# A change to a kernel

A Trainium2 kernel in raw Bass. Each change is traced through the code before it is run; then its result is given, and at the end why.

## The inputs

The reference program's inputs, by name, type and shape:

~~~text
L0_attn_hidden_states: float32 [16, 256, 128]
L0_attn_Wq: float32 [128, 1024]
L0_attn_Wkv: float32 [128, 2048]
L0_attn_Wo: float32 [1024, 128]
L0_attn_bo: float32 [128]
L0_ffn_signatures_raw: float32 [64, 128]
L0_ffn_knot_values: float32 [8]
L0_ffn_temperature: float32 [1]
L0_ffn_compress_w1: float32 [128, 32]
L0_ffn_compress_b1: float32 [32]
L0_ffn_compress_w2: float32 [32, 2]
L0_ffn_compress_b2: float32 [2]
L0_ffn_spline_w1: float32 [64, 2, 16]
L0_ffn_spline_b1: float32 [64, 16]
L0_ffn_spline_w2: float32 [64, 16, 1]
L0_ffn_spline_b2: float32 [64, 1]
L0_ffn_directions: float32 [64, 128]
L0_ffn_norm_gamma: float32 [128]
L0_ffn_norm_beta: float32 [128]
L0_ffn_output_scale: float32 [1]
L1_attn_wq_lin: float32 [128, 128]
L1_attn_bq_lin: float32 [128]
L1_attn_wk_lin: float32 [128, 128]
L1_attn_bk_lin: float32 [128]
L1_attn_wv_lin: float32 [128, 128]
L1_attn_bv_lin: float32 [128]
L1_attn_wq_loc: float32 [128, 128]
L1_attn_bq_loc: float32 [128]
L1_attn_wk_loc: float32 [128, 128]
L1_attn_bk_loc: float32 [128]
L1_attn_wv_loc: float32 [128, 128]
L1_attn_bv_loc: float32 [128]
L1_attn_wo: float32 [128, 128]
L1_attn_bo: float32 [128]
L1_attn_wg1: float32 [384, 128]
L1_attn_bg1: float32 [128]
L1_attn_wg2: float32 [128, 128]
L1_attn_bg2: float32 [128]
L1_attn_rel_bias: float32 [129, 16]
L1_attn_ln_g: float32 [128]
L1_attn_ln_b: float32 [128]
L1_ffn_ln_g: float32 [128]
L1_ffn_ln_b: float32 [128]
L1_ffn_Wq: float32 [128, 1024]
L1_ffn_Wk: float32 [128, 1024]
L1_ffn_Wv: float32 [128, 1024]
L1_ffn_q_scale: float32 [16, 1, 64]
L1_ffn_k_scale: float32 [16, 1, 64]
L1_ffn_Wo: float32 [1024, 128]
L1_ffn_gate_w: float32 [128, 8]
L1_ffn_gate_b: float32 [8]
L1_ffn_w1: float32 [8, 128, 512]
L1_ffn_b1: float32 [8, 512]
L1_ffn_w2: float32 [8, 512, 128]
L1_ffn_b2: float32 [8, 128]
~~~

## The kernel

This version passes the check below. Parts that the changes do not touch are left out, as marked.

~~~python
import concourse.bass as bass
from concourse import mybir
from collections import namedtuple
from contextlib import ExitStack
F32 = mybir.dt.float32
BF16 = mybir.dt.bfloat16
ALU = mybir.AluOpType
ACT = mybir.ActivationFunctionType
AX = mybir.AxisListType.X
NB, S, D = 16, 256, 128
P = 128
NT = S // P
NP = 2
TT = NP * NT
TOK = NP * S
NH, DH = 16, 64
NC = NH * DH // P
CL, TPC, KN = 8, 8, 8
TILES = CL * TPC
GRID, COMP = 16, 32
WH, WD = 16, 8
QT = 64
HALF = 32
KEY0 = [0, 32, 96, 128]
NE, FF = 8, 512
FC = FF // P
EPS = 1e-5
NEG = -1e30
CAUSAL_FILL = -1e9
TBL = 2 * GRID + GRID + GRID + 1 + D
COLS = {}
ROWS = {}
def _place(table, names):
    at = 0
    for name, n in names:
        table[name] = (at, n)
        at += n
    return at
N_COLS = _place(COLS, [("l1_g", 1), ("l1_b", 1), ("bq_lin", 1), ("bq_loc", 1), ("bk_loc", 1), ("bv_loc", 1),
                       ("bg1", 1), ("bg2", 1), ("f_g", 1), ("f_b", 1), ("cb1", 1), ("oscale", 1), ("temp", 1),
                       ("qs", NC), ("ks", NC), ("b1", NE * FC), ("headmask", WH)])
N_ROWS = _place(ROWS, [("bo0", D), ("gamma", D), ("beta", D), ("bk_lin", D), ("bv_lin", D), ("bo1", D),
                       ("f_g", D), ("f_b", D), ("gate_b", NE), ("knots", KN), ("jlo", KN - 1), ("jhi", KN - 1),
                       ("first", 8)])
ORDER = {
# ... lines 46 to 79 left out
    ("last", "scalar"):
        "000001000011001101100111011001111110001100111111100000001111000011110000111100001111000011110000"
        "11110000111100001111000000000000000000000000000000000000000",
    ("first", "gpsimd"):
        "000010011010101101000111001110101000000000",
    ("both", "gpsimd"):
        "000110101110110001100111001110011010111111111111100110101010101001101011001010011010000011000",
    ("last", "gpsimd"):
        "000101101101110011001010101101001101010100101100000",
    ("both", "sync"):
        "1111111011",
}
KINDS = ["first", "both", "both", "last"]
def merged(order, *programs):
    for program in programs:
        next(program, None)
    for n in order or "0" * 9999:
        next(programs[int(n)], None)
def whole_net(nc, d):
    ctx = ExitStack()
    with ctx:
        def sb(name, shape, dt=F32):
            return ctx.enter_context(nc.sbuf_tensor(name, shape, dt))
        def sem(name):
            return ctx.enter_context(nc.semaphore(name))
# ... lines 105 to 107 left out
        ident_bf = sb("ident_bf", [P, P], BF16)
        causal = sb("causal", [P, 2 * P])
        W0 = sb("W0", [P, 2, NH * DH])
        wv0 = sb("wv0", [P, NH * DH])
# ... lines 112 to 124 left out
        WB = 3
# ... lines 126 to 128 left out
        b2 = sb("b2", [NE, D])
        half_neg = sb("half_neg", [P, 32])
        half_bg2 = sb("half_bg2", [P, 1])
        inv_t = sb("inv_t", [P, 1])
# ... lines 133 to 138 left out
        GQ = sb("GQ", [P, NH, S])
# ... lines 140 to 147 left out
        ET0 = sb("ET0", [P, 4, 2, S])
        QK0 = GQ[:, :, :].rearrange("p (c a) n -> p c a n", a=2)
        qlinT = ET0[:, 0, :, :].rearrange("p a n -> p (a n)")
        q_e = ET0[:, 1, :, :].rearrange("p a n -> p (a n)")
        linT, winT = qlinT, q_e
        nm0 = sb("nm0", [P, NH, NT])
        rs0 = sb("rs0", [P, NH, NT])
        ri0 = sb("ri0", [P, NH, NT])
        y1 = sb("y1", [P, TT, D])
        x1 = sb("x1", [P, TT, D])
        x2 = sb("x2", [P, TT, D])
        xn = sb("xn", [P, TT, D])
        x3 = sb("x3", [P, TT, D])
        xn3 = sb("xn3", [P, TT, D])
        fT = sb("fT", [P, TOK])
        lin = fT[:, :].rearrange("p (t n) -> p t n", t=TT)
        den = sb("den", [P, TT])
        hT = sb("hT", [P, TOK])
        st1 = sb("st1", [P, TT, 6])
        mv1 = sb("mv1", [P, TT, 2])
        ve1 = sb("ve1", [P, 2, TT])
        rstd1 = sb("rstd1", [P, 2, TT])
        gel = sb("gel", [COMP + 1, TOK])
        comp = sb("comp", [P, TT, 2])
        ec = sb("ec", [P, TT * 8])
        el = sb("el", [P, TT * 8])
        gates = sb("gates", [P, TT, 8])
        gmax = sb("gmax", [P, TT])
        hot_c = sb("hot_c", [P, TT, 8])
        hot_l = sb("hot_l", [P, TT, 8])
        sel = sb("sel", [P, TT, TPC])
        mag = sb("mag", [P, TT])
        fx = sb("fx", [P, TT * 8])
        picked = sb("picked", [P, TT * 8, 3])
        spare = GQ[:, :, :].rearrange("p h n -> p (h n)")
        used = [0]
        def part(n):
            used[0] += n
            return spare[:, used[0] - n:used[0]]
# ... lines 187 to 200 left out
        VW = sb("VW", [P, NP, 4, WH, WD + 1])
        nmw = sb("nmw", [P, 4, 4])
        rsw = sb("rsw", [P, NP, 8 * 4])
        win = sb("win", [P, NT, D])
        xh = sb("xh", [P, TT, D])
        xn2 = sb("xn2", [P, TT, D])
        yo = xn2
        h2T = sb("h2T", [P, TOK])
        QK = sb("QK", [P, 2, NC, S])
        hid = QK[:, :, :, :].rearrange("p a (f b) n -> p a f (b n)", f=FC)
        OT2 = QK[:, 0, :, :]
        V2 = sb("V2", [P, NT, NH * DH])
        work2 = sb("work2", [P, 3072])
        sqn = work2[:, 0:2048].rearrange("p (a h n) -> p a h n", a=4, h=8)
        E2 = work2[:, 0:1536].rearrange("p (a n) -> p a n", a=4)
        ET2 = work2[:, 1536:3072].rearrange("p (a n) -> p a n", a=4)
        ss = sb("ss", [P, 8, 8])
        rn = sb("rn", [P, 8, 8])
        nm2 = sb("nm2", [P, NH, NT])
        rs2 = sb("rs2", [P, NH, NT])
        ri2 = sb("ri2", [P, NH, NT])
        st2 = sb("st2", [P, TT, 6])
        mv2 = sb("mv2", [P, TT, 2])
        ve2 = sb("ve2", [P, 1, TT])
        rstd2 = sb("rstd2", [P, 1, TT])
        gl = sb("gl", [P, TT, NE])
        gm = sb("gm", [P, TT])
        gs = sb("gs", [P, TT])
        gateT = sb("gateT", [NE, TOK])
        acc = sb("acc", [P, TT, D])
        QK0_b = QK[:, :, :, :].rearrange("p a c n -> p (a c n)").rearrange("p (c a n) -> p c a n", a=2, n=S)
        OT0_b = QK0_b[:, :, 0, :]
        E0_b = work2[:, 0:2048].rearrange("p (h t n) -> p h t n", h=4, t=NT)
        ET0_b = wbuf[:, 0:2048].rearrange("p (h t n) -> p h t n", h=4, t=NT)
        QK_b = GQ[:, :, :].rearrange("p (a c) n -> p a c n", a=2)
        OT2_b = QK_b[:, 0, :, :]
        E0_all = E0[:, :, :, :].rearrange("p h t n -> p (h t n)")
        sqn_b = E0_all.rearrange("p (a h n) -> p a h n", a=4, h=8)
        E2_b = E0_all[:, 0:1536].rearrange("p (a n) -> p a n", a=4)
        ET2_b = ET0[:, :, :, :].rearrange("p h t n -> p (h t n)")[:, 0:1536].rearrange("p (a n) -> p a n", a=4)
        ss_b = sb("ss_b", [P, 8, 8])
        rn_b = sb("rn_b", [P, 8, 8])
        wqT = spare[0:DH, 0:NH * P].rearrange("p (h n) -> p h n", h=NH)
        wkT = spare[0:DH, NH * P:2 * NH * P].rearrange("p (h n) -> p h n", h=NH)
        ps = ctx.enter_context(nc.psum_tensor("ps", [P, 8, 512], F32))
        bank1 = [ps[:, n, :] for n in range(4)]
        bank2 = [ps[:, 4 + n, :] for n in range(4)]
        def col(name, n=0, w=1):
            at = COLS[name][0] + n
            return cols[:, at:at + w]
        def row(name):
            at, n = ROWS[name]
            return rows[:, at:at + n]
        def row_t(name):
            at, n = ROWS[name]
            return rows[:, at:at + n].unsqueeze(1).broadcast_to((P, TT, n))
        def tri(ap, a):
            return ap.rearrange("p (a n) -> p a n", a=a)
        w_low = sem("w_low")
# ... lines 260 to 268 left out
        HB = NH // 2
# ... lines 270 to 280 left out
        A_BANK = [bank1[0], bank1[1], bank1[3], bank2[3]]
        SETUP_POOL, SETUP_DVE = 6, 25
        def setup_sync(sp):
            for dst, src in low_loads:
                sp.dma_start(dst, src).then_inc(w_low, 16)
            for dst, src in high_loads:
                sp.dma_start(dst, src).then_inc(w_high, 16)
            for dst, src in cols_loads:
                sp.dma_start(dst, src).then_inc(w_cols, 16)
            for dst, src in v_loads:
                sp.dma_start(dst, src).then_inc(w_v, 16)
            for dst, src in rows_loads:
                sp.dma_start(dst, src).then_inc(w_rows, 16)
            for dst, src in rest_loads:
                sp.dma_start(dst, src).then_inc(w_rest, 16)
        def setup_pe(pe):
            pe.wait_ge(w_low, 16 * len(low_loads))
            for u in range(4):
                if u == 2:
                    pe.wait_ge(w_high, 16 * len(high_loads))
                for j in range(HB):
                    last = nc.tensor.transpose(A_BANK[u][:, j * DH:(j + 1) * DH],
                                               (wqT, wkT)[u % 2][:, HB * (u // 2) + j, :], ident[0:DH, 0:DH])
                last.then_inc(a_ready, 1)
        def setup_act(act):
            for u in range(4):
                act.wait_ge(a_ready, u + 1)
                nc.scalar.activation(W0[:, u % 2, (u // 2) * 512:(u // 2 + 1) * 512], A_BANK[u], ACT.Copy,
                                     scale=(DH ** -0.5, 1.0)[u % 2]).then_inc(a_copied, 1)
            act.wait_ge(w_cols, 16 * len(cols_loads))
        def setup_pool_consts(pool):
            for n, (ap, value) in enumerate(((half_neg[:, :], -0.5), (vlin1[:, :, 1, :], 1.0), (gel[COMP:COMP + 1, :], 1.0),
                                             (VW[:, :, :, :, WD], 1.0), (causal[:, :], 0.0))):
                nc.gpsimd.memset(ap, value).then_inc(setup_pool, 1)
                pool.wait_ge(setup_pool, n + 1)
            nc.gpsimd.affine_select(out=causal[:, P:2 * P], in_=causal[:, P:2 * P], compare_op=ALU.is_ge, fill=CAUSAL_FILL,
                                    base=0, pattern=[[-1, P]], channel_multiplier=1).then_inc(setup_pool, 1)
            pool.wait_ge(w_rows, 16 * len(rows_loads))
        class SetupLink:
            n = 0
            def __call__(self, dve, ins):
                self.n += 1
                ins.then_inc(setup_dve, 1)
                dve.wait_ge(setup_dve, self.n)
        setup_link = SetupLink()
        def setup_cols(dve):
            link = setup_link
            dve.wait_ge(w_cols, 16 * len(cols_loads))
            link(dve, nc.vector.tensor_scalar(half_bg2[:, :], col("bg2"), 0.5, None, ALU.mult))
            link(dve, nc.vector.tensor_scalar(inv_t[:, :], col("temp"), 1e-6, None, ALU.add))
            link(dve, nc.vector.reciprocal(inv_t[:, :], inv_t[:, :]))
# ... lines 332 to 338 left out
            link(dve, nc.vector.tensor_scalar(low, sig, -0.3, None, ALU.is_lt))
            link(dve, nc.vector.tensor_tensor(q, q, low, ALU.subtract))
            link(dve, nc.vector.tensor_tensor(q, q, sig, ALU.subtract))
            link(dve, nc.vector.tensor_tensor(sig, sig, q, ALU.add))
            by = sig.rearrange("p (c t) -> p t c", c=CL)
# ... lines 344 to 348 left out
            link(dve, nc.vector.tensor_scalar(total, total, 0.0, None, ALU.is_gt))
            link(dve, nc.vector.tensor_tensor(router[:, 0:CL], total, neg, ALU.subtract))
        def setup_rows(dve):
            link = setup_link
            dve.wait_ge(w_rows, 16 * len(rows_loads))
            dve.wait_ge(w_low, 16 * len(low_loads))
            k = row("knots")
            link(dve, nc.vector.tensor_copy(ident_bf[:, :], ident[:, :]))
            link(dve, nc.vector.tensor_copy(knot_tab[:, 0, :], k[:, 0:KN - 1]))
            link(dve, nc.vector.tensor_tensor(knot_tab[:, 1, :], k[:, 1:KN], k[:, 0:KN - 1], ALU.subtract))
            link(dve, nc.vector.tensor_copy(knot_tab[:, 2, :], row("jlo")))
            assert link.n == SETUP_DVE
# ... lines 361 to 364 left out
            x1_ready x1tr x1T_ready route_ready gelu_ready compress_ready comp_ready sc_copied exp_c sel_ready exp_l
            hot_ready hot_tr hotT_ready got_ready x2_ready x2b_ready xn_ready xn_tr hT_ready
            lin_qk lin_v q_exp k_exp klin_raw qlin_ready klin_ready vlin_ready kv_done kv_copied lin_done lin_ready lin_tr linT_ready
            loc_q loc_k qloc_ready kloc_ready qm_ready vm_ready vm_proj
            w_sc w_add w_max w_exp w_sum w_tr w_et w_av w_scaled win_tr winT_ready
            g1_done g1_ready g2_done g_tanh mixed o1_done x3_ready
            x3_taken dve2 acc_ready ve2_ready rstd2_ready tr2 hT2_ready
            o2_ready o2_tr o2T_ready gate_done gl_ready gexp_done gate_ready gate_tr gateT_ready
            hid_done hid_ready out_done out_used y_ready y_stored w_e0 w_e1 w_e2 pre_proj pre_copied
        """.split()
        names += [name + half for half in "12" for name in """
            proj proj_act proj_dve v_proj v_act v_dve qk_proj sq sq_sum ss rn qn qk_tr q_copied k_copied
            sc max exp ri norm w_trn et_act et_dve av ot wo_done
        """.split()]
        s = {name: sem(name) for name in names}
        COUNT = {}
        COUNT.update(dict.fromkeys("""
            dve1
        """.split(), (61, 61, 61, 0)))
        COUNT.update(dict.fromkeys("""
            exp1 exp2
        """.split(), (32, 64, 64, 32)))
        COUNT.update(dict.fromkeys("""
            x_next
        """.split(), (32, 32, 0, 0)))
        COUNT.update(dict.fromkeys("""
            ri1 norm1 w_trn1 ri2 norm2 w_trn2
        """.split(), (16, 32, 32, 16)))
        COUNT.update(dict.fromkeys("""
            max1
        """.split(), (16, 32, 32, 16)))
        COUNT.update(dict.fromkeys("""
            max2
        """.split(), (16, 32, 32, 16)))
        COUNT.update(dict.fromkeys("""
            w_sc w_add w_max w_exp w_tr w_et w_av
        """.split(), (16, 16, 16, 0)))
# ... lines 402 to 435 left out
        """.split(), (1, 1, 1, 0)))
        COUNT.update(dict.fromkeys("""
            w_e0 w_e1
        """.split(), (0, 96, 96, 96)))
        COUNT.update(dict.fromkeys("""
            w_e2
        """.split(), (0, 64, 64, 64)))
        COUNT.update(dict.fromkeys("""
            hid_done hid_ready
        """.split(), (0, 32, 32, 32)))
        COUNT.update(dict.fromkeys("""
            y_stored
        """.split(), (0, 16, 16, 16)))
        COUNT.update(dict.fromkeys("""
            qk_proj2 sq2 sq_sum2 ss2 rn2 qn2 qk_tr2
        """.split(), (0, 16, 16, 8)))
        COUNT.update(dict.fromkeys("""
            dve2
        """.split(), (0, 14, 14, 14)))
        COUNT.update(dict.fromkeys("""
            out_done out_used
        """.split(), (0, 9, 9, 9)))
        COUNT.update(dict.fromkeys("""
            v_proj2 q_copied2 k_copied2
        """.split(), (0, 8, 8, 4)))
        COUNT.update(dict.fromkeys("""
            v_act2 v_dve2
        """.split(), (0, 4, 4, 2)))
        COUNT.update(dict.fromkeys("""
            ve2_ready rstd2_ready
        """.split(), (0, 3, 3, 3)))
        COUNT.update(dict.fromkeys("""
            acc_ready
        """.split(), (0, 2, 2, 2)))
        COUNT.update(dict.fromkeys("""
            x3_taken tr2 hT2_ready o2_ready o2_tr o2T_ready gate_done gl_ready gexp_done gate_ready
            gate_tr gateT_ready y_ready
# ... lines 473 to 482 left out
        PARTS = NB // NP + 1
        base = {}
        def kind(p):
            return 0 if p == 0 else 3 if p == PARTS - 1 else 2 if p == PARTS - 2 else 1
        def start(p):
            base.update((name, sum(COUNT[name][kind(x)] for x in range(p))) for name in names)
            return [(True, False), (True, True), (True, True), (False, True)][kind(p)]
        def order(p, engine):
            return ORDER.get((KINDS[kind(p)], engine))
        def upto(name, n=0):
            return base[name] + n
        class Chain:
            def __init__(self, eng, name):
                self.eng, self.sem, self.n = eng, s[name], upto(name)
            def __call__(self, ins):
                self.n += 1
                ins.then_inc(self.sem, 1)
                yield
                self.eng.wait_ge(self.sem, self.n)
        HP = NH // 2
        Lane = namedtuple("Lane", "tag bank QK V E ET OT nm rs ri sqn ss rn")
        def sem_of(lane, name):
            return s[name + lane.tag]
# ... lines 506 to 509 left out
        def first_sync(sp, next_pair, both):
            if next_pair > PARTS - 2:
                return
            yield
            sp.wait_ge(s["xb_ready"], upto("xb_ready", 1))
            sp.wait_ge(s["proj1"], upto("proj1", 12))
            if not both:
                sp.wait_ge(s["proj2"], upto("proj2", 12))
            sp.dma_start(xT[:, :, :], d["xT"][next_pair, :, :, :])\
                .then_inc(s["x_next"], 16)
            sp.dma_start(xr[:, :, :], d["xr"][next_pair, :, :, :])\
                .then_inc(s["x_next"], 16)
        def first_proj(pe, bank, b, u):
            if u < 8:
                for j in range(2):
                    last = nc.tensor.matmul(bank[:, j * S:(j + 1) * S], W0[:, j, u * P:(u + 1) * P], xT[:, b, :],
                                            start=True, stop=True)
            else:
                t, c = divmod(u - 8, 2)
                last = nc.tensor.matmul(bank, xT[:, b, t * P:(t + 1) * P], wv0[:, c * 512:(c + 1) * 512],
                                        start=True, stop=True)
            return last
        def first_to(L, u):
            if u < 8:
                return L.QK[:, u, :, :]
            t, c = divmod(u - 8, 2)
            return L.V[:, t, c * 512:(c + 1) * 512]
        def first_from(bank, u):
            return tri(bank, 2) if u < 8 else bank
        def first_heads_pe(pe, L, b, n, m):
            if m is not None:
                for u in range(12):
# ... lines 542 to 547 left out
                    if not upto("x1tr"):
                        if u == 8:
                            pe.wait_ge(w_v, 16 * len(v_loads))
                        pe.wait_ge(a_copied, 2 if u < 4 else 4)
                    first_proj(pe, L.bank[u % 3], b, u).then_inc(sem_of(L, "proj"), 1)
# ... lines 553 to 593 left out
            if not upto("x1tr"):
                pe.wait_ge(w_rows, 16 * len(rows_loads))
            out_proj(L.bank[0], L.OT, wo0).then_inc(sem_of(L, "wo_done"), 1)
        def first_pe(pe, both):
# ... lines 598 to 603 left out
            if not both:
                pe.wait_ge(w_rest, 16 * len(rest_loads))
                pe.wait_ge(setup_dve, SETUP_DVE)
                pe.wait_ge(setup_pool, SETUP_POOL)
# ... lines 608 to 688 left out
            def window_weights_T(V):
                pe.wait_ge(s["w_exp"], upto("w_exp", V + 1))
                if V:
                    pe.wait_ge(s["w_et"], upto("w_et", V))
                else:
                    pe.wait_ge(s["vm_ready"], upto("vm_ready", NP))
                for hd in range(4):
                    last = nc.tensor.transpose(bank1[2][:, hd * P:(hd + 1) * P], Sw[:, V % 4, hd, :], ident[:, :])
                last.then_inc(s["w_tr"], 1)
            WU = 8 * NP
            for v in range(WU // 2 + 2):
# ... lines 700 to 737 left out
                for V in (2 * v - 4, 2 * v - 3):
                    if 0 <= V:
# ... lines 740 to 745 left out
                        for hd in range(4):
                            for j in range(2):
                                h, q = 4 * g + hd, QT * (hd % 2)
                                o = (p * WH + h) * (WD + 1)
                                last = nc.tensor.matmul(bank1[3][QT * j:QT * (j + 1), o:o + WD + 1],
                                                        ETw[:, 4 * g + hd // 2 * 2 + j, q:q + QT],
                                                        VW[:, b, 2 * p + j, h, :], start=True, stop=True)
                        last.then_inc(s["w_av"], 1)
                if 0 <= 2 * v - 1 < WU:
# ... lines 755 to 774 left out
        def weights0_T(pe, L, n, g):
            pe.wait_ge(sem_of(L, "norm"), upto("norm" + L.tag, NH * n + g + 1))
            if g >= 1:
                et_wait(pe, L, n, g - 1)
            for k in range(2):
                for t in range(NT):
                    last = nc.tensor.transpose(L.bank[2][:, k * S + t * P:k * S + (t + 1) * P],
                                               L.E[:, g % 4, t, k * P:(k + 1) * P], ident[:, :])
            last.then_inc(sem_of(L, "w_trn"), 1)
        def gate_hidden(b):
            pe = nc.tensor
            pe.wait_ge(s["winT_ready"], upto("winT_ready", b + 1))
            for j, r in enumerate((linT, winT, hT[:, :])):
                last = nc.tensor.matmul(bank1[b][:, 0:S], wg1[:, j, :], r[:, b * S:(b + 1) * S],
                                        start=(j == 0), stop=(j == 2))
            last.then_inc(s["g1_done"], 1)
        def spare_work(pe, bank, n):
            for _ in range(n):
                nc.tensor.matmul(tri(bank, 4), ident_bf[:, :], ident_bf[:, :].unsqueeze(1).broadcast_to((P, 4, P)),
                                 start=True, stop=True)
        def window_T(b):
            nc.tensor.wait_ge(s["w_scaled"], upto("w_scaled", b + 1))
            for t in range(NT):
                last = nc.tensor.transpose(bank1[3][:, t * P:(t + 1) * P], win[:, t, :], ident[:, :])
            last.then_inc(s["win_tr"], 1)
        def et_wait(eng, L, n, g):
            eng.wait_ge(sem_of(L, "et_dve" if g % 2 else "et_act"), upto(("et_dve" if g % 2 else "et_act") + L.tag, 8 * n + g // 2 + 1))
        def transposed(bank, src):
            for t in range(TT):
                last = nc.tensor.transpose(bank[:, t * P:(t + 1) * P], src[:, t, :], ident[:, :])
            return last
        def out_proj(bank, OT, wo):
            for t in range(NT):
                for c in range(NC):
                    last = nc.tensor.matmul(bank[:, t * P:(t + 1) * P], OT[:, c, t * P:(t + 1) * P], wo[:, c, :],
                                            start=(c == 0), stop=(c == NC - 1))
            return last
        def first_heads_act(act, L, b, n, m):
# ... lines 813 to 820 left out
            for u in range(HP + 1):
                for i in range(2):
# ... lines 823 to 833 left out
                    if i == 0 and 1 <= u <= HP:
                        g = 2 * u - 2
                        act.wait_ge(sem_of(L, "w_trn"), upto("w_trn" + L.tag, NH * n + g + 1))
                        if u >= 3:
                            act.wait_ge(sem_of(L, "av"), upto("av" + L.tag, HP * n + u - 2))
                        nc.scalar.activation(L.ET[:, g % 4, :, :], tri(L.bank[2], 2), ACT.Copy)\
                            .then_inc(sem_of(L, "et_act"), 1)
        def first_act(act, both):
# ... lines 842 to 882 left out
            act.wait_ge(s["kv_done"], upto("kv_done", 1))
            nc.scalar.activation(kv[:, :, :], tri(bank1[2][:, 0:NP * (D + 1)], NP), ACT.Copy)\
                .then_inc(s["kv_copied"], 1)
            yield
            act.wait_ge(s["lin_tr"], upto("lin_tr", 1))
            nc.scalar.activation(linT, bank1[2], ACT.Copy).then_inc(s["linT_ready"], 1)
            def window_exp(V):
                act.wait_ge(s["w_max"], upto("w_max", V + 1))
                for hd in range(4):
                    ins = nc.scalar.activation(Sw[:, V % 4, hd, :], Sw[:, V % 4, hd, :], ACT.Exp,
                                               bias=nmw[:, V % 4, hd:hd + 1])
                ins.then_inc(s["w_exp"], 1)
            def window_copy(V):
                act.wait_ge(s["w_tr"], upto("w_tr", V + 1))
                if V >= 4:
                    act.wait_ge(s["w_av"], upto("w_av", V - 3))
                nc.scalar.activation(ETw[:, 4 * (V % 4):4 * (V % 4) + 4, :], tri(bank1[2], 4), ACT.Copy)\
                    .then_inc(s["w_et"], 1)
            for v in range(4 * NP + 1):
                for i in range(2):
                    yield
                    if v:
                        window_copy(2 * v - 2 + i)
                    yield
                    if v < 4 * NP:
                        window_exp(2 * v + i)
            yield
            for b in range(NP):
                act.wait_ge(s["g2_done"], upto("g2_done", b + 1))
                nc.scalar.activation(gt[:, b * S:(b + 1) * S], bank1[2 + b][:, 0:S], ACT.Tanh, bias=half_bg2[:, :],
                                     scale=0.5).then_inc(s["g_tanh"], 1)
        def layer_norm(link, dve, src, outs, half, k):
            st, mv, ve, rstd = (st1, mv1, ve1, rstd1) if half == 1 else (st2, mv2, ve2, rstd2)
            yield
            for t in range(TT):
                ins = nc.vector.bn_stats(st[:, t, :], src[:, t, :])
            yield from link(ins)
            for t in range(TT):
                ins = nc.vector.bn_aggr(mv[:, t, :], st[:, t, :])
            yield from link(ins)
            for n in range(len(outs)):
                ins = nc.vector.tensor_scalar(ve[:, n, :], mv[:, :, 1], (1.0, 1.0 + EPS)[n], (EPS, EPS * EPS)[n],
                                              ALU.mult, ALU.add)
            ins.then_inc(s[f"ve{half}_ready"], 1)
            yield
            dve.wait_ge(s[f"rstd{half}_ready"], upto(f"rstd{half}_ready", k + 1))
            if half == 2 and k == 0 and upto("y_stored"):
                dve.wait_ge(s["y_stored"], upto("y_stored"))
            last = []
            for n, dst in reversed(list(enumerate(outs))):
                for t in range(TT):
                    ins = nc.vector.tensor_scalar(dst[:, t, :], src[:, t, :], mv[:, t, 0:1], rstd[:, n, t:t + 1],
                                                  ALU.subtract, ALU.mult)
                last.insert(0, ins)
            return last
        def rstd_step(pool, half, k, n=1):
            ve, rstd = (ve1, rstd1) if half == 1 else (ve2, rstd2)
            yield
            pool.wait_ge(s[f"ve{half}_ready"], upto(f"ve{half}_ready", k + 1))
            nc.gpsimd.tensor_tensor(rstd[:, 0:n, :], ve[:, 0:n, :], tri(half_neg[:, 0:n * TT], n), ALU.pow)\
                .then_inc(s[f"rstd{half}_ready"], 1)
        def calibrate(link, e):
            n = TT * 8
            yield from link(nc.vector.tensor_scalar(fx[:, :], e[:, :], 1.0, None, ALU.add))
            yield from link(nc.vector.reciprocal(fx[:, :], fx[:, :]))
            yield from link(nc.vector.tensor_scalar(fx[:, :], fx[:, :], float(KN - 1), None, ALU.mult))
            f = fx[:, :].unsqueeze(2).broadcast_to((P, n, KN - 1))
            nc.vector.tensor_tensor(m_a, f, row("jlo").unsqueeze(1).broadcast_to((P, n, KN - 1)), ALU.is_ge)
            yield from link(nc.vector.tensor_tensor(m_b, f, row("jhi").unsqueeze(1).broadcast_to((P, n, KN - 1)),
                                         ALU.is_lt))
            yield from link(nc.vector.tensor_tensor(m_a, m_a, m_b, ALU.mult))
            yield from link(nc.vector.tensor_tensor(pick, m_a.unsqueeze(2).broadcast_to((P, n, 3, KN - 1)),
                                         knot_tab[:, :, :].unsqueeze(1).broadcast_to((P, n, 3, KN - 1)), ALU.mult))
            yield from link(nc.vector.tensor_reduce(picked[:, :, :], pick, AX, ALU.add))
            g = gates[:, :, :].rearrange("p t n -> p (t n)")
            yield from link(nc.vector.tensor_tensor(g, fx[:, :], picked[:, :, 2], ALU.subtract))
            yield from link(nc.vector.tensor_tensor(g, g, picked[:, :, 1], ALU.mult))
            yield from link(nc.vector.tensor_tensor(g, g, picked[:, :, 0], ALU.add))
        def first_max(link, hot_):
            b = (P, TT, 8)
            yield from link(nc.vector.tensor_reduce(gmax[:, :], gates[:, :, :], AX, ALU.max))
            yield from link(nc.vector.tensor_tensor(gates[:, :, :], gates[:, :, :], gmax[:, :].unsqueeze(2).broadcast_to(b), ALU.is_ge))
            yield from link(nc.vector.tensor_tensor(gates[:, :, :], gates[:, :, :], row_t("first"), ALU.mult))
            yield from link(nc.vector.tensor_reduce(gmax[:, :], gates[:, :, :], AX, ALU.max))
            return nc.vector.tensor_tensor(hot_[:, :, :], gates[:, :, :], gmax[:, :].unsqueeze(2).broadcast_to(b), ALU.is_equal)
        def first_heads_dve(dve, L, b, n, m):
# ... lines 969 to 978 left out
            for u in range(HP + 2):
                for i in range(2):
                    yield
                    if u < HP:
                        dve.wait_ge(sem_of(L, "sc"), upto("sc" + L.tag, HP * n + u + 1))
                        nc.vector.tensor_reduce(L.nm[:, 2 * u + i, :], tri(L.bank[i], 2), AX, ALU.max, negate=True)\
                            .then_inc(sem_of(L, "max"), 1)
                for i in range(2):
# ... lines 987 to 996 left out
                if 1 <= u <= HP:
                    g = 2 * u - 1
                    dve.wait_ge(sem_of(L, "w_trn"), upto("w_trn" + L.tag, NH * n + g + 1))
                    if u >= 3:
                        dve.wait_ge(sem_of(L, "av"), upto("av" + L.tag, HP * n + u - 2))
                    nc.vector.tensor_copy(L.ET[:, g % 4, :, :], tri(L.bank[2], 2)).then_inc(sem_of(L, "et_dve"), 1)
            yield
            dve.wait_ge(sem_of(L, "wo_done"), upto("wo_done" + L.tag, n + 1))
            if n == 0:
                dve.wait_ge(s["xb_ready"], upto("xb_ready", 1))
            y = slice(b * NT, (b + 1) * NT)
            nc.vector.tensor_tensor(y1[:, y, :], tri(L.bank[0][:, 0:S], 2), xb[:, y, :], ALU.add)\
                .then_inc(s["y1_ready"], 1)
        def first_dve(dve, both):
# ... lines 1011 to 1019 left out
            if not both:
                dve.wait_ge(w_rest, 16 * len(rest_loads))
                dve.wait_ge(setup_pool, SETUP_POOL)
            (yield from layer_norm(link, dve, y1, [x1], 1, 0))[0].then_inc(s["x1_ready"], 1)
            yield
            dve.wait_ge(s["route_ready"], upto("route_ready", 1))
            nc.vector.tensor_scalar(scores, tri(bank1[0], 4)[:, :, 0:CL + TILES], inv_t[:, :], -87.0,
                                    ALU.mult, ALU.max).then_inc(s["sc_copied"], 1)
            yield
# ... lines 1029 to 1052 left out
            for j in range(2):
                ins = nc.vector.tensor_copy(got[:, 2 * j:2 * j + 2, :], tri(bank1[j], 2)[:, :, 0:TBL])
            yield from link(ins)
            yield
            dve.wait_ge(s["comp_ready"], upto("comp_ready", 1))
            G = GRID
            def bc(ap):
                return ap.broadcast_to((P, TT, G))
# ... lines 1061 to 1084 left out
            dve.wait_ge(s["lin_qk"], upto("lin_qk", 1))
            yield from link(nc.vector.tensor_tensor(klin, tri(bank1[2], 4), row_t("bk_lin"), ALU.add))
            nc.vector.tensor_scalar(q_e, bank1[3], col("bq_lin"), 0.0, ALU.add, ALU.min)
            nc.vector.tensor_scalar(k_e, klin, 0.0, None, ALU.min).then_inc(s["klin_raw"], 1)
            yield
            dve.wait_ge(s["lin_v"], upto("lin_v", 1))
            nc.vector.tensor_tensor(vlin1[:, :, 0, :], tri(bank1[0], 4), row_t("bv_lin"), ALU.add)\
                .then_inc(s["vlin_ready"], 1)
            yield
# ... lines 1094 to 1102 left out
            dve.wait_ge(s["lin_done"], upto("lin_done", 1))
            of = [tri(bank1[3 - b][:, 0:NT * (D + 1)], NT) for b in range(NP)]
            for b in range(NP):
                ins = nc.vector.tensor_scalar(den[:, b * NT:(b + 1) * NT], of[b][:, :, D], 1e-6, None, ALU.add)
# ... lines 1107 to 1112 left out
            def scaled(b):
                dve.wait_ge(s["w_av"], upto("w_av", 8 * (b + 1)))
                out = bank1[3][:, 0:NT * WH * (WD + 1)].rearrange("p (h n) -> p h n", n=WD + 1)
                nc.vector.reciprocal(rsw[:, b, :], out[:, :, WD]).then_inc(s["w_sum"], 1)
                dve.wait_ge(s["w_sum"], upto("w_sum", b + 1))
                if b:
                    dve.wait_ge(s["win_tr"], upto("win_tr", b))
                nc.vector.tensor_tensor(win[:, :, :].rearrange("p t (h n) -> p (t h) n", n=WD),
                                        out[:, :, 0:WD],
                                        rsw[:, b, :].unsqueeze(2).broadcast_to((P, NT * WH, WD)), ALU.mult)\
                    .then_inc(s["w_scaled"], 1)
            def win_biased(b):
                dve.wait_ge(s["win_tr"], upto("win_tr", b + 1))
                nc.vector.tensor_scalar(winT[:, b * S:(b + 1) * S], bank1[3][:, 0:S], col("bv_loc"), None, ALU.add)\
                    .then_inc(s["winT_ready"], 1)
            for v in range(4 * NP):
                for i in range(2):
                    yield
                    V = 2 * v + i
                    p, g = V // 4 % 2, V % 4
                    dve.wait_ge(s["w_sc"], upto("w_sc", V + 1))
                    if V >= 4:
                        dve.wait_ge(s["w_tr"], upto("w_tr", V - 3))
                    nc.vector.tensor_tensor(Sw[:, V % 4, :, :], tri(bank1[i], 4), bias_t[:, p, 4 * g:4 * g + 4, :],
                                            ALU.add).then_inc(s["w_add"], 1)
                    if i == 0 and v and v % 4 == 2 and v >= 4:
# ... lines 1139 to 1143 left out
                if v == 0:
                    for a in range(NP):
                        yield
                        dve.wait_ge(s["vm_proj"], upto("vm_proj", a + 1))
                        nc.vector.tensor_copy(VW[:, a, :, :, 0:WD],
                                              bank1[3 - a].rearrange("p (t h n) -> p t h n", t=4, h=WH))\
                            .then_inc(s["vm_ready"], 1)
# ... lines 1151 to 1184 left out
        def first_heads_pool(pool, L, b, n):
            for g in range(NH):
                yield
                pool.wait_ge(sem_of(L, "ri"), upto("ri" + L.tag, NH * n + g + 1))
                nc.gpsimd.tensor_tensor(L.E[:, g % 4, :, :], L.E[:, g % 4, :, :],
                                        L.ri[:, g, :].unsqueeze(2).broadcast_to((P, NT, S)), ALU.mult)\
                    .then_inc(sem_of(L, "norm"), 1)
        def first_pool(pool, both):
            yield
            if both:
                pool.wait_ge(s["x_next"], upto("x_next"))
                pool.wait_ge(s["x3_ready"], upto("x3_ready"))
            nc.gpsimd.tensor_tensor(xb[:, :, :], xr[:, :, :], row_t("bo0"), ALU.add).then_inc(s["xb_ready"], 1)
            if both:
                yield from first_heads_pool(pool, first_a, 0, 0)
# ... lines 1200 to 1204 left out
            pool.wait_ge(s["hotT_ready"], upto("hotT_ready", 1))
            nc.gpsimd.tensor_tensor(xb[:, :, :], x1[:, :, :], row_t("beta"), ALU.add).then_inc(s["x1b_ready"], 1)
            yield from rstd_step(pool, 1, 1)
            yield from rstd_step(pool, 1, 2, 2)
            yield
            pool.wait_ge(s["x2_ready"], upto("x2_ready", 1))
            nc.gpsimd.tensor_tensor(xb[:, :, :], x2[:, :, :], x2[:, :, :], ALU.add).then_inc(s["x2b_ready"], 1)
            pool.wait_ge(s["x2b_ready"], upto("x2b_ready", 1))
            nc.gpsimd.tensor_tensor(xb[:, :, :], xb[:, :, :], row_t("bo1"), ALU.add).then_inc(s["x2b_ready"], 1)
            if not both:
                pool.wait_ge(setup_dve, SETUP_DVE)
# ... lines 1216 to 1225 left out
        def ahead_pe(pe, p):
            for u in range(12 if p < PARTS - 2 else 0):
                yield
                if u == 0:
                    pe.wait_ge(s["x_next"], upto("x_next", 32))
                    if p:
                        pe.wait_ge(s["out_used"], upto("out_used", NE + 1))
                    else:
                        pe.wait_ge(s["y1_ready"], upto("y1_ready", NP))
                if u >= 3:
                    pe.wait_ge(s["pre_copied"], upto("pre_copied", u - 2))
                first_proj(pe, bank2[u % 3], 0, u).then_inc(s["pre_proj"], 1)
        def ahead_act(act, p):
            for u in range(12 if p < PARTS - 2 else 0):
                yield
                act.wait_ge(s["pre_proj"], upto("pre_proj", u + 1))
                if u == 0:
                    act.wait_ge(s["w_sc"], upto("w_sc", 8 * NP))
                    act.wait_ge(s["w_av"], upto("w_av", 8 * NP))
                nc.scalar.activation(first_to(first_a, u), first_from(bank2[u % 3], u), ACT.Copy)\
                    .then_inc(s["pre_copied"], 1)
        QKU = [(half, kind, t) for half in range(2) for kind in range(2) for t in range(NT)]
# ... lines 1248 to 1386 left out
        def weights_T(pe, L, n, g):
            pe.wait_ge(sem_of(L, "norm"), upto("norm" + L.tag, NH * n + g + 1))
            if g >= 1:
                et_wait(pe, L, n, g - 1)
            for j in range(3):
                last = nc.tensor.transpose(L.bank[2][:, j * P:(j + 1) * P], L.E[:, g % 4, j * P:(j + 1) * P], ident[:, :])
            last.then_inc(sem_of(L, "w_trn"), 1)
        def v2_bank(L, u):
            return L.bank[(0, 1, 3, 2)[u]]
        def v2_wait(eng, L, n, u):
            eng.wait_ge(sem_of(L, "v_dve" if u % 2 else "v_act"), upto(("v_dve" if u % 2 else "v_act") + L.tag, 2 * n + u // 2 + 1))
        def qk_bank(L, u):
            return L.bank[(0, 1, 3)[u % 3]]
        def qk_wait(eng, L, n, v):
            kind = QKU[v][1]
            done = sum(1 for x in QKU[:v + 1] if x[1] == kind)
            eng.wait_ge(sem_of(L, "k_copied" if kind else "q_copied"), upto(("k_copied" if kind else "q_copied") + L.tag, 4 * n + done))
# ... lines 1404 to 1536 left out
        def second_dve(dve, both):
# ... lines 1538 to 1564 left out
            dve.wait_ge(s["out_done"], upto("out_done", 1))
            nc.vector.tensor_copy(acc[:, :, :], tri(bank2[3], TT)).then_inc(s["out_used"], 1)
            dve.wait_ge(s["out_used"], upto("out_used", 1))
            for x in range(NE):
# ... lines 1569 to 1600 left out
        def second_pool(pool, both):
            if both:
                yield from second_heads_pool(pool, second_a, 0, 0)
                yield from second_heads_pool(pool, second_a, 1, 1)
            else:
                yield from second_heads_pool(pool, second_a, 0, 0)
            yield from rstd_step(pool, 2, 0)
            yield from rstd_step(pool, 2, 1)
            yield from rstd_step(pool, 2, 2)
# ... lines 1610 to 1626 left out
            def _(dve):
                setup_cols(dve)
                for p in range(PARTS):
                    first, second = start(p)
                    if first and second:
                        merged(order(p, "vector"), first_dve(dve, True), second_dve(dve, True))
                    elif first:
                        merged(order(p, "vector"), first_dve(dve, False), first_heads_dve(dve, first_b, 1, 0, 0))
                    else:
                        merged(order(p, "vector"), second_dve(dve, False), second_heads_dve(dve, second_b, 1, 0))
            @block.tensor
            def _(pe):
                setup_pe(pe)
                for p in range(PARTS):
                    first, second = start(p)
                    if first and second:
                        merged(order(p, "tensor"), first_pe(pe, True), second_pe(pe, True), ahead_pe(pe, p))
                    elif first:
                        merged(order(p, "tensor"), first_pe(pe, False), first_heads_pe(pe, first_b, 1, 0, 0), ahead_pe(pe, p))
                    else:
                        merged(order(p, "tensor"), second_pe(pe, False), second_heads_pe(pe, second_b, 1, 0))
            @block.scalar
            def _(act):
                setup_act(act)
                for p in range(PARTS):
                    first, second = start(p)
                    if first and second:
                        merged(order(p, "scalar"), first_act(act, True), second_act(act, True), ahead_act(act, p))
                    elif first:
                        merged(order(p, "scalar"), first_act(act, False), first_heads_act(act, first_b, 1, 0, 0), ahead_act(act, p))
                    else:
                        merged(order(p, "scalar"), second_act(act, False), second_heads_act(act, second_b, 1, 0))
            @block.gpsimd
            def _(pool):
                setup_pool_consts(pool)
                for p in range(PARTS):
                    first, second = start(p)
                    if first and second:
                        merged(order(p, "gpsimd"), first_pool(pool, True), second_pool(pool, True))
                    elif first:
                        merged(order(p, "gpsimd"), first_pool(pool, False), first_heads_pool(pool, first_b, 1, 0))
                    else:
                        merged(order(p, "gpsimd"), second_pool(pool, False), second_heads_pool(pool, second_b, 1, 0))
            @block.sync
            def _(sp):
                setup_sync(sp)
                for p in range(PARTS):
                    first, second = start(p)
                    if first and second:
                        merged(order(p, "sync"), first_sync(sp, p + 1, True), second_sync(sp, p - 1))
                    elif first:
                        merged(order(p, "sync"), first_sync(sp, p + 1, False))
                    else:
                        merged(order(p, "sync"), second_sync(sp, p - 1))
                sp.wait_ge(s["y_stored"], upto("y_stored", 16))
def kernel(**inputs):
# ... lines 1683 to 1687 left out
    X = x["L0_attn_hidden_states"]
    pad = np.zeros((NP, D, S), f)
    def by_pair(a):
        return a.reshape(-1, NP, *a.shape[1:])
    XT = by_pair(np.concatenate([X.transpose(0, 2, 1), pad])).transpose(0, 2, 1, 3)
    XR = np.concatenate([X, pad.reshape(NP, S, D)]).reshape(-1, TT, P, D).transpose(0, 2, 1, 3)
    def chunks(w):
        return w.reshape(-1, P, w.shape[-1]).transpose(1, 0, 2)
    def heads_T(w):
        return w.reshape(D, NH, DH).transpose(2, 1, 0)
# ... lines 1698 to 1746 left out
    d = {k: nc.dram_tensor("in_" + k, v.shape, F32, kind="ExternalInput").ap() for k, v in arrays.items()}
    d["y"] = nc.dram_tensor("out_y", (NB // NP, P, TT, D), F32, kind="ExternalOutput").ap()
# ... lines 1749 to 1752 left out
~~~

## The check

Each version is built for the chip and then run in the instruction-level simulator with its race detector on. The run must end, and the outputs must be finite and agree with the reference within bounds. A version can fail by a data race, a semaphore race, a deadlock, NaN or inf, wrong values, a read of memory that it has not written, or a refusal by the build. The simulator fills memory that was never written with NaN and refuses most reads of bytes that still belong to an earlier tile.

## Change 1, to the kernel above

~~~diff
--- before.py
+++ after.py
@@ -163,9 +163,8 @@
         lin = fT[:, :].rearrange("p (t n) -> p t n", t=TT)
         den = sb("den", [P, TT])
         hT = sb("hT", [P, TOK])
-        st1 = sb("st1", [P, TT, 6])
-        mv1 = sb("mv1", [P, TT, 2])
-        ve1 = sb("ve1", [P, 2, TT])
+        st1 = sb("st1", [P, TT, 9])
+        mv1 = sb("mv1", [P, 3, TT])
         rstd1 = sb("rstd1", [P, 2, TT])
         gel = sb("gel", [COMP + 1, TOK])
         comp = sb("comp", [P, TT, 2])
@@ -219,9 +218,8 @@
         nm2 = sb("nm2", [P, NH, NT])
         rs2 = sb("rs2", [P, NH, NT])
         ri2 = sb("ri2", [P, NH, NT])
-        st2 = sb("st2", [P, TT, 6])
-        mv2 = sb("mv2", [P, TT, 2])
-        ve2 = sb("ve2", [P, 1, TT])
+        st2 = sb("st2", [P, TT, 9])
+        mv2 = sb("mv2", [P, 2, TT])
         rstd2 = sb("rstd2", [P, 1, TT])
         gl = sb("gl", [P, TT, NE])
         gm = sb("gm", [P, TT])
@@ -310,7 +308,8 @@
             act.wait_ge(w_cols, 16 * len(cols_loads))
         def setup_pool_consts(pool):
             for n, (ap, value) in enumerate(((half_neg[:, :], -0.5), (vlin1[:, :, 1, :], 1.0), (gel[COMP:COMP + 1, :], 1.0),
-                                             (VW[:, :, :, :, WD], 1.0), (causal[:, :], 0.0))):
+                                             (VW[:, :, :, :, WD], 1.0), (st1[:, :, 6:8], 0.0), (st2[:, :, 6:8], 0.0),
+                                             (st1[:, :, 8], D * EPS), (st2[:, :, 8], D * EPS), (causal[:, :], 0.0))):
                 nc.gpsimd.memset(ap, value).then_inc(setup_pool, 1)
                 pool.wait_ge(setup_pool, n + 1)
             nc.gpsimd.affine_select(out=causal[:, P:2 * P], in_=causal[:, P:2 * P], compare_op=ALU.is_ge, fill=CAUSAL_FILL,
@@ -380,7 +379,7 @@
         COUNT = {}
         COUNT.update(dict.fromkeys("""
             dve1
-        """.split(), (61, 61, 61, 0)))
+        """.split(), (59, 59, 59, 0)))
         COUNT.update(dict.fromkeys("""
             exp1 exp2
         """.split(), (32, 64, 64, 32)))
@@ -451,7 +450,7 @@
         """.split(), (0, 16, 16, 8)))
         COUNT.update(dict.fromkeys("""
             dve2
-        """.split(), (0, 14, 14, 14)))
+        """.split(), (0, 11, 11, 11)))
         COUNT.update(dict.fromkeys("""
             out_done out_used
         """.split(), (0, 9, 9, 9)))
@@ -912,18 +911,20 @@
                 nc.scalar.activation(gt[:, b * S:(b + 1) * S], bank1[2 + b][:, 0:S], ACT.Tanh, bias=half_bg2[:, :],
                                      scale=0.5).then_inc(s["g_tanh"], 1)
         def layer_norm(link, dve, src, outs, half, k):
-            st, mv, ve, rstd = (st1, mv1, ve1, rstd1) if half == 1 else (st2, mv2, ve2, rstd2)
+            st, mv, rstd = (st1, mv1, rstd1) if half == 1 else (st2, mv2, rstd2)
             yield
             for t in range(TT):
-                ins = nc.vector.bn_stats(st[:, t, :], src[:, t, :])
+                ins = nc.vector.bn_stats(st[:, t, 0:6], src[:, t, :])
             yield from link(ins)
             for t in range(TT):
-                ins = nc.vector.bn_aggr(mv[:, t, :], st[:, t, :])
-            yield from link(ins)
-            for n in range(len(outs)):
-                ins = nc.vector.tensor_scalar(ve[:, n, :], mv[:, :, 1], (1.0, 1.0 + EPS)[n], (EPS, EPS * EPS)[n],
-                                              ALU.mult, ALU.add)
-            ins.then_inc(s[f"ve{half}_ready"], 1)
+                ins = nc.vector.bn_aggr(mv[:, 0:2, t], st[:, t, :])
+            if len(outs) == 2:
+                yield from link(ins)
+                ins = nc.vector.tensor_scalar(mv[:, 2, :], mv[:, 1, :], 1.0 + EPS, EPS, ALU.mult, ALU.subtract)
+                ins.then_inc(s[f"ve{half}_ready"], 1)
+            else:
+                ins.then_inc(s[f"ve{half}_ready"], 1)
+                yield
             yield
             dve.wait_ge(s[f"rstd{half}_ready"], upto(f"rstd{half}_ready", k + 1))
             if half == 2 and k == 0 and upto("y_stored"):
@@ -931,15 +932,15 @@
             last = []
             for n, dst in reversed(list(enumerate(outs))):
                 for t in range(TT):
-                    ins = nc.vector.tensor_scalar(dst[:, t, :], src[:, t, :], mv[:, t, 0:1], rstd[:, n, t:t + 1],
+                    ins = nc.vector.tensor_scalar(dst[:, t, :], src[:, t, :], mv[:, 0, t:t + 1], rstd[:, n, t:t + 1],
                                                   ALU.subtract, ALU.mult)
                 last.insert(0, ins)
             return last
         def rstd_step(pool, half, k, n=1):
-            ve, rstd = (ve1, rstd1) if half == 1 else (ve2, rstd2)
+            mv, rstd = (mv1, rstd1) if half == 1 else (mv2, rstd2)
             yield
             pool.wait_ge(s[f"ve{half}_ready"], upto(f"ve{half}_ready", k + 1))
-            nc.gpsimd.tensor_tensor(rstd[:, 0:n, :], ve[:, 0:n, :], tri(half_neg[:, 0:n * TT], n), ALU.pow)\
+            nc.gpsimd.tensor_tensor(rstd[:, 0:n, :], mv[:, 1:1 + n, :], tri(half_neg[:, 0:n * TT], n), ALU.pow)\
                 .then_inc(s[f"rstd{half}_ready"], 1)
         def calibrate(link, e):
             n = TT * 8
~~~

### Trace

1. Hunks in the diff's order.
 - Buffers, half 1: `st1` becomes [P, TT, 9], `mv1` becomes [P, 3, TT], and `ve1` is removed.
 - Buffers, half 2: `st2` becomes [P, TT, 9], `mv2` becomes [P, 2, TT], and `ve2` is removed.
 - `setup_pool_consts`: four memsets are added before `causal`, on columns 6:8 and 8 of `st1` and `st2`, each incrementing `setup_pool`.
 - `COUNT`: `dve1` goes from 61 to 59, `dve2` from 14 to 11.
 - `layer_norm`: `bn_stats` writes columns 0:6, `bn_aggr` reads nine columns and writes `mv[:, 0:2, t]`. With one output the second link and the `tensor_scalar` vanish. With two outputs row 2 of `mv` is computed.
 - Normalise takes its mean from `mv[:, 0, t:t + 1]`. `rstd_step` reads `mv[:, 1:1 + n, :]`.

2. Arithmetic. The two triples from `bn_stats` must be (count, mean, squared deviation sum) for the added triple (0, 0, D·EPS) to make sense. The Trainium skill does not give this layout. Under it the count stays 128, the mean is unmoved because weight 0 is added, and the variance gains 128·1e-5/128 = EPS. Row 1 is then v' = var + EPS, the old `ve[:, 0, :]`. The old second row was (1+EPS)·var + EPS². Substituting var = v' − EPS gives (1+EPS)·v' − EPS, which is exactly `1.0 + EPS, EPS, ALU.mult, ALU.subtract`. The values agree up to rounding.

3. Shapes. TT is 4, so `mv[:, 0:2, t]` is two elements at step 4 in one partition, and `st[:, t, :]` is nine contiguous floats, three whole triples. `mv1[:, 1:3, :]` is [P, 2, 4], matching `rstd[:, 0:2, :]` and `tri(half_neg[:, 0:8], 2)`. For half 2, `mv2[:, 1:2, :]` is in range because all three calls `rstd_step(pool, 2, k)` use n=1. The mean scalar is a [P, 1] fp32 operand in SBUF, the same dtype as the other scalar. Everything Pool touches is SBUF.

4. Chain counts. Each layer norm used two links. A one-output call now uses one, a two-output call still two. The Pool side has `rstd_step` for half 1 at k=0 (its line is left out), k=1 with n=1, k=2 with n=2, and k=3 with n=2 (its line is left out too). So half 1 loses 2: 61 − 2 = 59. Half 2 has three n=1 steps and loses 3: 14 − 3 = 11. Both constants match. Three of the half 1 `layer_norm` calls and those of half 2 are in left-out lines; the n arguments fix their kind.

5. Merge order strings count generator steps, so does the number of yields change? Before: the first `yield`, two links, one `yield`, making four. One output now: `yield`, link, `yield`, `yield`, four. Two outputs: `yield`, link, link, `yield`, four. The order strings still line up.

6. Does removing the second link expose the mean read? In the one-output path the last `bn_aggr` increments `ve{half}_ready`. Pool does `pool.wait_ge(s[f"ve{half}_ready"], ...)`, then increments `rstd{half}_ready`. The Vector engine waits `rstd{half}_ready` before any `tensor_scalar` reads `mv[:, 0, t:t + 1]`. The path bn_aggr → Pool → normalise carries semaphores at both ends. The earlier three `bn_aggr` precede the fourth on a queue the skill's PSUM page calls strict FIFO, and the fourth's increment stands for the loop. In the two-output path `yield from link(ins)` waits before `mv[:, 1, :]` is read.

7. Reuse of `mv`. Pool now reads `mv` itself. The next call's `bn_aggr` overwrites rows 0 and 1 only after the Vector engine has passed the earlier `rstd_ready` wait, whose increment comes from the completed Pool read. Row 2 of `mv1` is rewritten under the same wait. `st` columns 6:9 are never overwritten: `bn_stats` names `0:6` only.

8. `setup_pool` values. `SETUP_POOL, SETUP_DVE = 6, 25` is not touched. Increments are now: half_neg 1, vlin1 2, gel 3, VW 4, `st1` 6:8 5, `st2` 6:8 6, `st1` 8 7, `st2` 8 8, causal memset 9, affine_select 10. The consumers' `wait_ge(setup_pool, SETUP_POOL)` open at 6, while 7 to 10 may still run. Which accesses lose their direct wait? `st1[:, :, 8]`, `st2[:, :, 8]` and `causal`.

9. `st1[:, :, 8]`, first trip, p = 0. Pool executes `pool.wait_ge(setup_pool, n + 1)` after each memset, so it passes 7, 8 and 9 before issuing affine_select. `first_pool` then issues the `xb` add with `xb_ready`. On the Vector engine the `y1` add is preceded by `if n == 0: dve.wait_ge(s["xb_ready"], upto("xb_ready", 1))`, and `layer_norm` on `y1` follows those adds. So memset 7 → Pool wait → `xb_ready` → Vector wait → `bn_aggr`. The stale constant does not reach this read. `st2` is first read in p = 1, later on the same path.

10. `causal`: its memset is awaited at 9 by Pool, but affine_select (10) has no waiter now. Its readers are in left-out lines; the name and the three-block weights place it in the second half's attention, first run in p = 1. Between stand many Pool instructions whose semaphores lead there: `xb_ready`, the `rstd1_ready` steps, the `x2b_ready` adds. The skill says the GpSimd queue is strict FIFO, but warns that consecutive Pool instructions are no barrier between cores. Does that break it? Each core finishes its share of affine_select before starting the `xb` add, and the skill says an instruction completes only when all eight cores are done. So `xb_ready` implies affine_select has landed on every core. The first half of pair 0, which waits on `xb_ready` through `y1`, feeds everything in the second half. An ordering exists, though indirect.

11. Do 6 and the further increments make an ambiguous wait? Pool awaits each memset before the next, so value 6 has one source. `setup_pool` is not reused in printed lines. PE's first-part reads of `vlin1`, `gel` and `VW` need 2 to 4, and `half_neg` needs 1; all lie under 6.

12. Space: `st1` and `st2` grow 48 bytes each per partition, while the `mv`/`ve` pairs shrink by 16 bytes each. The growth is trivial.

13. Weighing. No certain fault was found. The riskiest new access is `bn_aggr` reading column 8 while `SETUP_POOL` is still 6; `dve.wait_ge(s["xb_ready"], upto("xb_ready", 1))` behind Pool's own per-memset waits closes it. The remaining doubts are `causal`, ordered only through Pool's completion order, and the unstated triple layout. The forecast is a pass, with a data race on `causal` as the likeliest alternative.

Verdict before the run: it passes the check (chance of passing: 77 in 100).

### Result

The version passed the check.

## Why change 1 passed

A near version read memory that it had not written, or went out of bounds:

~~~text
RuntimeError: Attempt to read data for sbuf tensor st1 (id: 53) accessed memory that's partially uninitialized
~~~

From that version to this one:

~~~diff
--- before.py
+++ after.py
@@ -309,5 +309,6 @@
         def setup_pool_consts(pool):
             for n, (ap, value) in enumerate(((half_neg[:, :], -0.5), (vlin1[:, :, 1, :], 1.0), (gel[COMP:COMP + 1, :], 1.0),
-                                             (VW[:, :, :, :, WD], 1.0), (causal[:, :], 0.0))):
+                                             (VW[:, :, :, :, WD], 1.0), (st1[:, :, 6:8], 0.0), (st2[:, :, 6:8], 0.0),
+                                             (st1[:, :, 8], D * EPS), (st2[:, :, 8], D * EPS), (causal[:, :], 0.0))):
                 nc.gpsimd.memset(ap, value).then_inc(setup_pool, 1)
                 pool.wait_ge(setup_pool, n + 1)
@@ -379,5 +380,5 @@
         COUNT.update(dict.fromkeys("""
             dve1
-        """.split(), (58, 58, 58, 0)))
+        """.split(), (59, 59, 59, 0)))
         COUNT.update(dict.fromkeys("""
             exp1 exp2
~~~

The easiest place to break is `nc.vector.bn_aggr(mv[:, 0:2, t], st[:, t, :])`, which now reads nine columns while `bn_stats` writes only `st[:, t, 0:6]`. Columns 6 to 8 are written by no instruction of `layer_norm`. The memsets on `st1[:, :, 6:8]`, `st2[:, :, 6:8]`, `st1[:, :, 8]` and `st2[:, :, 8]` fill them once with 0, 0 and `D * EPS`.

The near version lacks those four memsets and stopped with "sbuf tensor st1 ... partially uninitialized". It also has 58 in place of 59 for `dve1`; that count sets semaphore values and writes no memory, so only the memsets answer this message. The message names the tensor; `bn_aggr` as the reader is likely, since it is the printed read that goes past column 5. The rule, that memory must be written before it is read, comes from the check and the message.

`SETUP_POOL` stays 6 although Pool now makes ten increments, so a wait for 6 does not cover the column 8 memsets, numbers 7 and 8. They are ordered by `pool.wait_ge(setup_pool, n + 1)`, after which Pool issues the `xb` add; `dve.wait_ge(s["xb_ready"], upto("xb_ready", 1))` then precedes the `y1` add on Vector.

The values hold too: row 1 is var + EPS, and (1 + EPS)(var + EPS) − EPS equals the former (1 + EPS)·var + EPS². The counts 59 and 11 fit the removed links.

The trace in hindsight. The forecast was right. Step 9 decided it, by following the column 8 memsets through Pool's own waits to `xb_ready`; step 7 adds that `bn_stats` leaves columns 6:9 alone. 

Step 2 guessed the triple layout; outputs within the bounds support it. Step 10 rested on left-out readers of `causal` and guessed where they stand. The passing version still has that weaker wait: `affine_select` makes increment 10 while `SETUP_POOL` is 6. The detector reported no race on it in the simulator; the chip was not run. Step 4 inferred the left-out `layer_norm` calls from the printed `rstd_step` calls and the changed constants.

To carry over. When an aggregate is widened to read constant columns beside the statistics, check that every added column is written before the first read, and that a setup wait left at its old count still has another ordered path to the late memsets.
